# A change to a kernel

A Trainium2 kernel in raw Bass. Each change is traced through the code before it is run; then its result is given, and at the end why.

## The inputs

From the reference program:

~~~python
kernel_name = 'mk_gnn_ffn_d2_gnn_r8_99e1e2'
~~~

The reference program's inputs, by name, type and shape:

~~~text
x: float32 [1250, 512]
src: int32 [20000]
dst: int32 [20000]
L0_gnn_W: float32 [512, 1536]
L0_ffn_gate_w: float32 [512, 8]
L0_ffn_w1: float32 [8, 512, 256]
L0_ffn_w2: float32 [8, 256, 256]
L0_ffn_w3: float32 [8, 256, 512]
L0_ffn_n1: float32 [8, 256]
L0_ffn_n2: float32 [8, 256]
L1_gnn_W: float32 [512, 512]
L1_gnn_b: float32 [512]
L1_gnn_gamma: float32 [512]
L1_gnn_beta: float32 [512]
L1_ffn_w_gating: float32 [512, 6]
L1_ffn_gamma: float32 [512]
L1_ffn_w1: float32 [6, 512, 256]
L1_ffn_w2: float32 [6, 256, 512]
~~~

## The kernel

This version passes the check below. Parts that the changes do not touch are left out, as marked.

~~~python
from contextlib import ExitStack
import concourse.bass as bass
from concourse import mybir
F32 = mybir.dt.float32
BF16 = mybir.dt.bfloat16
I32 = mybir.dt.int32
U32 = mybir.dt.uint32
U16 = mybir.dt.uint16
ALU = mybir.AluOpType
ACT = mybir.ActivationFunctionType
X_AXIS = mybir.AxisListType.X
N, E = 1250, 20000
P, T = 125, 10
D, C = 512, 4
# ... lines 15 to 23 left out
TM = 128
E0, H0, K0 = 8, 256, 2
MT0 = (K0 * N + E0 * (TM - 1)) // TM
E1, H1 = 6, 256
MT1 = (N + E1 * (TM - 1)) // TM
LANES = 3
LN_EPS, RMS_EPS, GATE_EPS = 1e-5, 1e-6, 1e-9
assert E == EP * ET and N == P * T and MT0 % LANES == 0 and MT1 % LANES == 0
assert WIN * EP < 2 ** SHIFT and GEN_WIN * EP < 2 ** SHIFT and ET % GEN_WIN == 0
PIECES = ((0, 512), (512, 1024), (1024, N))
# ... lines 34 to 49 left out
def above_zero(eng, sem, value):
    if not (isinstance(value, int) and value <= 0):
        eng.wait_ge(sem, value)
def gnn_moe_kernel(nc, x, src, dst, L0_gnn_W, L0_ffn_gate_w, L0_ffn_w1, L0_ffn_w2, L0_ffn_w3,
                   L0_ffn_n1, L0_ffn_n2, L1_gnn_W, L1_gnn_b, L1_gnn_gamma, L1_gnn_beta,
                   L1_ffn_w_gating, L1_ffn_gamma, L1_ffn_w1, L1_ffn_w2, out):
    counts_d = nc.dram_tensor("counts_d", (N, N), F32).ap()
    logs_d = nc.dram_tensor("logs_d", (N, N), F32).ap()
    slots0_d = nc.dram_tensor("slots0_d", (MT0 * TM, D), F32).ap()
    slots1_d = nc.dram_tensor("slots1_d", (MT1 * TM, D), F32).ap()
    made0_d = nc.dram_tensor("made0_d", (MT0 * TM, D), F32).ap()
    made1_d = nc.dram_tensor("made1_d", (MT1 * TM, D), F32).ap()
    with ExitStack() as ctx:
# ... lines 63 to 66 left out
        X = sb("X", [P, T, D])
        XN = sb("XN", [P, T, D])
        XT = sb("XT", [128, C, N])
        R_W = sb("R_W", [128, 6144])
        R_B = sb("R_B", [128, 22500])
        R_A = sb("R_A", [128, 7680])
# ... lines 73 to 91 left out
        CT = R_A[0:P, 1900:1900 + N]
        lnCT = R_A[0:P, 3150:3150 + N]
        penalty = R_A[0:P, 4400:4400 + N]
        stage = R_A[0:P, 5650:5650 + N].rearrange("p (i n) -> p i n", i=T)
        idxT = R_B[0:EP, 6300:6300 + 3 * ET].rearrange("p (k t) -> p k t", k=3)
        win = R_B[0:EP, 6800:6800 + 3 * GEN_WIN].rearrange("p (k t) -> p k t", k=3)
        zero_rows = R_B[:, 7000:7512]
        ln_stage = R_B[0:P, 12500:12500 + N].rearrange("p (i n) -> p i n", i=T)
        sumCT = R_B[0:P, 5000:5000 + N]
        W1E = R_B[:, 0:8192].rearrange("p (e n) -> p e n", e=E0)
        W2E = R_B[:, 8192:12288].rearrange("p (e n) -> p e n", e=E0)
        W3E = R_B[:, 14308:22500].rearrange("p (e n) -> p e n", e=E0)
        N1B = R_W[:, 0:2048]
        N2B = R_W[:, 2048:4096]
        WG = R_W[:, 4096:6144].rearrange("p (c n) -> p c n", c=C)
        def lane(off, n):
            return [R_A[:, 2560 * k + off:2560 * k + off + n] for k in range(LANES)]
        xs, xsT, act1, h1n, h2n, hT, ys = (lane(0, 512), lane(512, 512), lane(1024, 256), lane(1280, 256),
                                           lane(1536, 256), lane(1792, 256), lane(2048, 512))
        CS_A = XT[0:P, :, :]
        CS_B = XN[:, :, :].rearrange("p i d -> p (i d)")[:, 0:C * N].rearrange("p (i n) -> p i n", i=C)
        CS_C = R_B[0:P, 10000:10000 + (T - 2 * C) * N].rearrange("p (i n) -> p i n", i=T - 2 * C)
# ... lines 114 to 123 stand in the diff
        rows = [R_A[0:P, D * n:D * n + D] if n < 12 else R_B[0:P, D * (n - 12):D * (n - 12) + D]
                for n in range(K0 * T)]
        count_rows = [R_B[0:P, 14308 + N * k:14308 + N * k + N] for k in range(5)]
        ident = sb("ident", [128, 128])
        zeros_b = sb("zeros_b", [1, 640], BF16)
# ... lines 129 to 137 left out
        inv_in = sb("inv_in", [P, T])
        inv_out = sb("inv_out", [P, T])
# ... lines 140 to 142 left out
        stats = sb("stats", [128, T, 6])
        mv = sb("mv", [128, T, 2])
        rstd = sb("rstd", [128, T])
        half_pow = sb("half_pow", [128, T])
        before = sb("before", [128, 128])
# ... lines 148 to 159 left out
        owner = R_B[0:1, 12288:12288 + 8 * MT0].rearrange("p (t e) -> p t e", e=8)
        owner_f = sb("owner_f", [1, MT0])
        owner_i = sb("owner_i", [1, MT0], I32)
# ... lines 163 to 165 left out
        sq = [R_B[:, 12544 + H0 * k:12544 + H0 * k + H0] for k in range(LANES)]
# ... lines 167 to 169 left out
        def bank(b, rows=128, cols=512, off=0):
            return ps[0:rows, 512 * b + off:512 * b + off + cols]
        normed = [XN[:, i, :] for i in range(T)]
        names = """x_in edges_in w_in wg_in consts zero_made zeros_out
# ... lines 174 to 176 left out
            ct_turned lnct_turned ct_moved lnct_moved counts_out
            dve_chain ln_stat ln_rstd xn_made xt_turned xt_moved v_turned v_moved
            qk_made qk_moved s_made z_made p_made p_turned pt_moved_a pt_moved_v o_made ot_moved ot_turned
            rden_made x_added x_stored
            gate_in w1e_in w2e_in w3e_in nrm_in log_made mask_made rank_made gen_fold
# ... lines 182 to 192 stand in the diff
        def S(n):
            return s[n]
        block = ctx.enter_context(nc.Block())
        count_rows_in = [sem(f"count_rows_in{k}") for k in range(5)]
# ... lines 197 to 204 stand in the diff
            sp.dma_start(raw_idx[:, 1, :], src.rearrange("(q e) -> q e", q=80)).then_inc(S("edges_in"), 16)
            sp.dma_start(X[:, :, :], x.rearrange("(i p) d -> p i d", p=P)).then_inc(S("x_in"), 16)
            sp.dma_start(Wqkv, L0_gnn_W.rearrange("(c p) n -> p c n", c=C)).then_inc(S("w_in"), 16)
            sp.dma_start(gate_w[:, :, :], L0_ffn_gate_w.rearrange("(c p) n -> p c n", c=C)).then_inc(S("gate_in"), 16)
            sp.wait_ge(S("zero_made"), 1)
            for d, n in ((slots0_d, MT0), (slots1_d, MT1)):
                sp.dma_start(d.rearrange("(t p) d -> p t d", p=TM),
                             zero_rows.unsqueeze(1).to_broadcast([TM, n, D])).then_inc(S("zeros_out"), 16)
            def store_counts(b):
                sp.wait_ge(S("ct_moved"), 3 * b + 3)
                sp.dma_start(counts_d[:, bass.ds(b * P, P)].rearrange("(i p) d -> p i d", p=P),
                             stage).then_inc(S("counts_out"), 16)
                sp.wait_ge(S("lnct_moved"), 3 * b + 3)
                sp.dma_start(logs_d[:, bass.ds(b * P, P)].rearrange("(i p) d -> p i d", p=P),
                             ln_stage).then_inc(S("logs_out"), 16)
# ... lines 220 to 225 left out
            sp.wait_ge(S("logs_out"), 16 * T)
# ... lines 227 to 229 left out
            for i in range(T):
                if i > 4:
                    sp.wait_ge(S("deg_out_made"), i - 4)
                sp.dma_start(count_rows[i % 5], counts_d[i * P:i * P + P, :]).then_inc(count_rows_in[i % 5], 16)
            load_logs(2)
            load_logs(3)
            sp.wait_ge(S("deg_out_made"), T)
# ... lines 237 to 242 left out
            for e in range(E0):
                sp.dma_start(W1E[:, e, :].rearrange("p (c n) -> p c n", c=C),
                             L0_ffn_w1[e].rearrange("(c p) n -> p c n", c=C)).then_inc(S("w1e_in"), 16)
# ... lines 246 to 250 left out
            sp.dma_start(WG, L1_gnn_W.rearrange("(c p) n -> p c n", c=C)).then_inc(S("wg_in"), 16)
            def mix_loads(slots, made, groups, ins, turned, outs, moved, meanwhile=None):
                def load(t, k, wait):
                    if wait is not None:
                        sp.wait_ge(turned, wait)
                    sp.dma_start(xs[k][:, :], slots[bass.ds(t * TM, TM), :]).then_inc(ins[k], 16)
                def store(t, k, g):
                    sp.wait_ge(moved, g * LANES + k + 1)
                    sp.dma_start(made[bass.ds(t * TM, TM), :], ys[k][:, :]).then_inc(outs[k], 16)
                for k in range(LANES):
                    load(k, k, None)
                with sp.Fori(0, groups - 1) as g:
                    for k in range(LANES):
                        load(g * LANES + LANES + k, k, g * LANES + k + 1)
                    for k in range(LANES):
                        store(g * LANES + k, k, g)
                if meanwhile is not None:
                    meanwhile()
                for k in range(LANES):
# ... lines 270 to 284 stand in the diff
            for e in range(E1):
                sp.dma_start(W1B[:, e, :].rearrange("p (c n) -> p c n", c=C),
                             L1_ffn_w1[e].rearrange("(c p) n -> p c n", c=C)).then_inc(S("w1b_in"), 16)
            sp.dma_start(GAM1, L1_ffn_gamma.partition_broadcast(128)).then_inc(S("gam_in"), 16)
# ... lines 289 to 300 stand in the diff
            sp.wait_ge(S("out_done"), 16 * T)
            sp.wait_ge(S("zeros_out"), 32)
        @block.tensor
        def _(pe):
            pe.wait_ge(S("consts"), 1)
            pe.wait_ge(S("idx_step"), 5)
            for k in range(3):
                for r in range(2):
                    ins = pe.transpose(bank(6, EP, 80, (2 * k + r) * 80), idx_f[:, k, EP * r:EP * r + EP],
                                       ident[0:80, 0:80])
# ... lines 311 to 315 left out
            for k in range(2):
                ins = pe.matmul(bank(7, 1, T, 320 + 16 * k), spans[:, 6 + k:7 + k], ident[0:T, 0:T],
# ... lines 318 to 360 left out
            with pe.Else():
                pe.nop().then_inc(S("gen_free"), GROUP)
                def general_block(b):
                    for w in range(ET // GEN_WIN):
                        above_zero(pe, S("gen_step"), b * (ET // GEN_WIN) + w)
# ... lines 366 to 369 left out
                    general_block(b)
            pe.end_ifs()
            def route(i, n_exp):
                for c in range(C):
                    ins = pe.matmul(bank(2, P, n_exp, 8 * i), XT[:, c, i * P:i * P + P],
# ... lines 375 to 382 stand in the diff
                        ins = pe.transpose(bank(i % 2, 128, P, c * P), source[i][:, c * 128:c * 128 + 128],
                                           ident[0:P, 0:P])
                    ins.then_inc(S("xt_turned"), 1)
# ... lines 386 to 391 stand in the diff
            pe.wait_ge(S("xt_moved"), T)
            pe.wait_ge(S("lnct_moved"), 3 * T)
            n = 0
            for part in (1, 0):
                for j in range(4):
                    for q, (a, z) in enumerate(PIECES):
                        above_zero(pe, S("qk_moved"), n - 3)
                        for c in range(C):
                            w = part * D + j * 128
                            ins = pe.matmul(bank(2 + n % 4, 128, z - a), Wqkv[:, c, w:w + 128], XT[:, c, a:z],
                                            start=c == 0, stop=c == C - 1)
                        ins.then_inc(S("qk_made"), 1)
                        n += 1
            for i in range(T):
                above_zero(pe, S("v_moved"), i - 1)
                for c in range(C):
                    ins = pe.matmul(bank(i % 2, P), XT[:, c, i * P:i * P + P], Wqkv[:, c, 2 * D:3 * D],
                                    start=c == 0, stop=c == C - 1)
# ... lines 410 to 453 left out
            def turn_output(u):
# ... lines 455 to 457 left out
                pe.transpose(bank(4 + n % 3, P, 128), OT[u % 2], ident[:, :]).then_inc(S("ot_turned"), 1)
# ... lines 459 to 492 left out
            def mix0(g, guard):
# ... lines 494 to 496 left out
                for k in lanes_:
                    pe.wait_ge(xs_in[k], 16 * g + 16)
                    turn_lane(k, 2 * k, xs[k], C, S("xs_turned"))
                for k in lanes_:
# ... lines 501 to 503 left out
                    expert_product(k, 2 * k + 1, xsT[k], W1E, e[k], C, H0, S("h1_made"))
# ... lines 505 to 515 left out
                    turn_lane(k, 2 * k, h2n[k], 2, S("h2_turned"))
                for k in lanes_:
                    pe.wait_ge(S("h2_moved"), g * LANES + k + 1)
                    expert_product(k, 2 * k + 1, hT[k], W3E, e[k], 2, D, S("y_made"))
            mix0(0, False)
# ... lines 521 to 553 stand in the diff
            pe.wait_ge(S("slot1_made"), 1)
            pe.wait_ge(S("w1b_in"), 16 * E1)
            pe.wait_ge(S("w2b_in"), 16 * E1)
            def mix1(g, guard):
                lanes_ = range(LANES)
# ... lines 559 to 565 stand in the diff
                    if guard:
                        pe.wait_ge(S("yy_moved"), g * LANES + k + 1 - LANES)
                    expert_product(k, 2 * k + 1, xsT[k], W1B, e[k], C, H1, S("hh_made"))
                for k in lanes_:
                    pe.wait_ge(S("gg_made"), g * LANES + k + 1)
                    turn_lane(k, 2 * k, act1[k], 2, S("gg_turned"))
                for k in lanes_:
                    pe.wait_ge(S("gg_moved"), g * LANES + k + 1)
                    expert_product(k, 2 * k + 1, hT[k], W2B, e[k], 2, D, S("yy_made"))
            mix1(0, False)
            with pe.Fori(1, MT1 // LANES) as g:
                mix1(g, True)
        @block.scalar
        def _(act):
            act.wait_ge(S("ctl_ready"), 1)
            all_hold = act.value_load(ctl[0:1, T:T + 1], min_val=0, max_val=1)
            def move_packed(b, buf):
                act.wait_ge(S("slots_free"), b * WIN + (WIN + GROUP))
                above_zero(act, S("unpacked_out"), b)
                act.activation(packed, ps[0:P, 1024 * buf:1024 * buf + HALF], ACT.Copy)\
                   .then_inc(S("packed_out"), 1)
            def counts_and_logs(b):
# ... lines 588 to 594 left out
                for q, (a, z) in enumerate(TPIECES):
                    act.wait_ge(S("ct_turned"), 3 * b + q + 1)
                    act.activation(stage[:, a:z, :],
                                   bank(4 + q, P, (z - a) * P).rearrange("p (i n) -> p i n", n=P), ACT.Copy)\
                       .then_inc(S("ct_moved"), 1)
                above_zero(act, S("logs_out"), b * 16)
                for q, (a, z) in enumerate(TPIECES):
                    act.wait_ge(S("lnct_turned"), 3 * b + q + 1)
                    act.activation(ln_stage[:, a:z, :],
                                   bank(4 + q, P, (z - a) * P).rearrange("p (i n) -> p i n", n=P), ACT.Copy)\
# ... lines 605 to 614 left out
                counts_and_logs(T - 1)
            with act.Else():
                counts_and_logs(0)
                with act.Fori(1, T) as b:
                    counts_and_logs(b)
# ... lines 620 to 631 stand in the diff
            for part in (1, 0):
                for j in range(4):
                    for q, (a, z) in enumerate(PIECES):
                        act.wait_ge(S("qk_made"), n + 1)
                        act.activation((KT if part else QT)[:, j, a:z], bank(2 + n % 4, 128, z - a), ACT.Copy,
# ... lines 637 to 643 left out
            def move_block(u, b):
                act.wait_ge(S("p_turned"), BLOCKS * u + b + 1)
                above_zero(act, S("o_made"), u - 1)
                act.activation(PT[u % 2][:, 4 * b:4 * b + 4, :],
                               bank(4 + RING_AT["block", u, b] % 3, P, 4 * P).rearrange("p (i n) -> p i n", n=P),
                               ACT.Copy).then_inc(S("pt_moved_a"), 1)
            def move_output(u):
                act.wait_ge(S("o_made"), u + 1)
                above_zero(act, S("ot_turned"), u - 1)
                act.activation(OT[u % 2], bank(7, 128, P), ACT.Copy).then_inc(S("ot_moved"), 1)
# ... lines 654 to 664 left out
            move_rows(T)
            act.wait_ge(S("gate_step"), 1)
            act.activation(gates[:, 0, :], gates[:, 0, :], ACT.Exp).then_inc(S("gate_exp"), 1)
            def mix0(g):
                lanes_ = range(LANES)
                for k in lanes_:
                    act.wait_ge(S("xs_turned"), g * LANES + k + 1)
                    act.activation(xsT[k], bank(2 * k), ACT.Copy).then_inc(S("xs_moved"), 1)
                for k in lanes_:
                    act.wait_ge(S("h1_made"), g * LANES + k + 1)
                    act.activation(act1[k], bank(2 * k + 1, TM, H0), ACT.Gelu).then_inc(S("g1_made"), 1)
                for k in lanes_:
                    act.wait_ge(S("h1_turned"), g * LANES + k + 1)
                    act.activation(hT[k], bank(2 * k, 128, 256), ACT.Copy).then_inc(S("h1_moved"), 1)
                for k in lanes_:
                    act.wait_ge(S("h2_made"), g * LANES + k + 1)
                    act.activation(act1[k], bank(2 * k + 1, TM, H0), ACT.Gelu).then_inc(S("g2_made"), 1)
                for k in lanes_:
                    act.wait_ge(S("h2_turned"), g * LANES + k + 1)
# ... lines 684 to 701 stand in the diff
                lanes_ = range(LANES)
                for k in lanes_:
                    act.wait_ge(S("z_turned"), g * LANES + k + 1)
                    act.activation(xsT[k], bank(2 * k), ACT.Copy).then_inc(S("z_moved"), 1)
                for k in lanes_:
                    act.wait_ge(S("hh_made"), g * LANES + k + 1)
                    act.activation(act1[k], bank(2 * k + 1, TM, H1), ACT.Gelu).then_inc(S("gg_made"), 1)
                for k in lanes_:
                    act.wait_ge(S("gg_turned"), g * LANES + k + 1)
                    act.activation(hT[k], bank(2 * k, 128, 256), ACT.Copy).then_inc(S("gg_moved"), 1)
            with act.Fori(0, MT1 // LANES) as g:
                mix1(g)
        @block.gpsimd
        def _(pool):
            c = [0]
            def link(ins):
                c[0] += 1
                ins.then_inc(S("pool_chain"), 1)
                pool.wait_ge(S("pool_chain"), c[0])
            pool.memset(zero_rows, 0.0).then_inc(S("zero_made"), 1)
            pool.memset(ident[:, :], 0.0)
# ... lines 723 to 740 left out
            def rstd_all(waited, n, eps, made):
                pool.wait_ge(waited, n)
                link(pool.tensor_scalar(rstd[0:P, :], mv[0:P, :, 1], 1.0, eps, ALU.mult, ALU.add))
                pool.tensor_tensor(rstd[0:P, :], rstd[0:P, :], half_pow[0:P, :], ALU.pow).then_inc(made, 1)
# ... lines 745 to 748 left out
            pool.wait_ge(S("xn_made"), 2 * T)
            for k in range(K0):
                for i in range(T):
                    pool.indirect_dma_start(slots0_d, bass.IndirectOffsetOnAxis(ap=slot[:, k, i:i + 1], axis=0),
                                            XN[:, i, :], None).then_inc(S("rows_out"), 16)
            pool.wait_ge(S("deg_out_made"), T)
# ... lines 755 to 757 left out
            pool.tensor_tensor(inv_out[:, :], inv_out[:, :], half_pow[0:P, :], ALU.pow).then_inc(S("degi_made"), 1)
            def inverse_rms(n, step, made, k):
                pool.wait_ge(step, n)
                pool.tensor_tensor(rms[:, k:k + 1], ssum[:, k:k + 1], half_pow[:, 0:1], ALU.pow).then_inc(made, 1)
# ... lines 762 to 766 left out
            for k in range(LANES):
                pool.wait_ge(y_out[k], 16 * (MT0 // LANES))
            pool.wait_ge(S("y_made"), MT0)
            def rstd_tile(waited, n, i, scale, made):
                r = rstd[0:P, i:i + 1]
                pool.wait_ge(waited, n)
                link(pool.tensor_scalar(r, mv[0:P, i, 1:2], 1.0, LN_EPS, ALU.mult, ALU.add))
                if scale is None:
                    pool.tensor_tensor(r, r, half_pow[0:P, 0:1], ALU.pow).then_inc(made, 1)
                else:
                    link(pool.tensor_tensor(r, r, half_pow[0:P, 0:1], ALU.pow))
                    pool.tensor_tensor(r, r, scale, ALU.mult).then_inc(made, 1)
            for i in range(T + 4):
                if i > 3:
                    n = i - 4
                    rstd_tile(S("ln_stat"), 2 * T + n + 1, n, inv_out[:, n:n + 1], S("ln_rstd"))
                for k in range(K0 if i < T else 0):
                    pool.indirect_dma_start(rows[K0 * i + k], None, made0_d,
# ... lines 785 to 805 stand in the diff
                                        bass.IndirectOffsetOnAxis(ap=slot[:, 0, i:i + 1], axis=0))\
                    .then_inc(rows_in[i], 16)
        @block.vector
        def _(dve):
            c = [0]
            def link(ins):
                c[0] += 1
                ins.then_inc(S("dve_chain"), 1)
                dve.wait_ge(S("dve_chain"), c[0])
# ... lines 815 to 820 left out
            dve.scalar_tensor_tensor(idx_f[:, 1, :], upper, -float(HALF), src_f, ALU.mult, ALU.add)\
               .then_inc(S("idx_step"), 1)
            dve.tensor_scalar(idx_f[:, 2, :], upper, float(2 ** SHIFT - 1), 1.0, ALU.mult, ALU.add)\
# ... lines 824 to 855 left out
            def row_stats(source, i):
                link(dve.bn_stats(stats[0:P, i, :], source[:, i, :]))
                dve.bn_aggr(mv[0:P, i, :], stats[0:P, i, :]).then_inc(S("ln_stat"), 1)
# ... lines 859 to 861 left out
            def layer_norm_rows(n, source, scale=None):
                dve.wait_ge(S("ln_rstd"), n)
                for i in range(T):
                    if scale is None:
                        dve.tensor_scalar(XN[:, i, :], source[:, i, :], mv[0:P, i, 0:1], rstd[0:P, i:i + 1],
                                          ALU.subtract, ALU.mult).then_inc(S("xn_made"), 1)
# ... lines 868 to 882 left out
            def floor_one(b):
                dve.wait_ge(S("ct_made"), b + 1)
                dve.tensor_scalar(lnCT, CT, 1.0, None, ALU.max).then_inc(S("max_made"), 1)
                dve.tensor_scalar(penalty, CT, 0.5, NEG, ALU.is_lt, ALU.mult).then_inc(S("pen_made"), 1)
            def log_counts(b):
                dve.wait_ge(S("ln_made"), b + 1)
                dve.wait_ge(S("pen_made"), b + 1)
                dve.tensor_tensor(lnCT, lnCT, penalty, ALU.add).then_inc(S("lnct_made"), 1)
            def hot_group(g0, w0, hot, free):
                for k in range(GROUP):
                    dve.wait_ge(free, g0 + k + 1)
                    dve.tensor_scalar(oh_dst[:, k, :], iota_dst, win[:, 0, w0 + k:w0 + k + 1], None, ALU.is_equal)
                    dve.tensor_scalar(oh_src[:, k, :], iota_src, win[:, 1, w0 + k:w0 + k + 1],
                                      win[:, 2, w0 + k:w0 + k + 1], ALU.is_equal, ALU.mult).then_inc(hot, 1)
# ... lines 897 to 921 left out
            with dve.Else():
                NW = ET // GEN_WIN
                with dve.Fori(0, T) as b:
                    for w in range(NW):
# ... lines 926 to 940 left out
                        else:
                            dve.tensor_tensor(sumCT, sumCT, unpacked, ALU.add).then_inc(S("gen_fold"), 1)
# ... lines 943 to 951 left out
            for i in range(T):
# ... lines 953 to 955 left out
                dve.tensor_copy(XN[:, i, :], bank(i % 2, P)).then_inc(S("v_moved"), 1)
# ... lines 957 to 979 left out
            def inverse_den(u):
# ... lines 981 to 985 left out
                dve.scalar_tensor_tensor(rden[:, two], neg_max[:, two], -0.1 * NEG, rden[:, two],
                                         ALU.is_lt, ALU.mult).then_inc(S("rden_made"), 1)
            def add_output(u):
# ... lines 989 to 992 left out
                for h in range(2):
                    xa = X[:, i, (2 * j + h) * DH:(2 * j + h) * DH + DH]
                    dve.scalar_tensor_tensor(xa, bank(4 + n % 3, P, DH, h * DH),
                                             rden[:, 2 * (u % 2) + h:2 * (u % 2) + h + 1], xa,
                                             ALU.mult, ALU.add).then_inc(S("x_added"), 1)
            def out_degree(i):
                dve.wait_ge(count_rows_in[i % 5], 16 * (i // 5) + 16)
                dve.tensor_reduce(deg_out[:, i:i + 1], count_rows[i % 5], X_AXIS, ALU.add)\
                   .then_inc(S("deg_out_made"), 1)
# ... lines 1002 to 1039 left out
            dve.tensor_tensor(gates[:, 0, :], top[:, :, 1], top[:, :, 0], ALU.subtract).then_inc(S("gate_step"), 1)
# ... lines 1041 to 1081 left out
            def mix0(g):
# ... lines 1083 to 1093 left out
                for k in lanes_:
                    n = g * LANES + k + 1
                    dve.wait_ge(S("rms_made"), n)
                    dve.scalar_tensor_tensor(h1n[k], act1[k], rms[:, k:k + 1], N1B[:, bass.ds(e[k] * H0, H0)],
                                             ALU.mult, ALU.mult).then_inc(S("n1_made"), 1)
# ... lines 1099 to 1106 left out
                for k in lanes_:
                    n = g * LANES + k + 1
                    dve.wait_ge(S("rms2_made"), n)
                    dve.scalar_tensor_tensor(h2n[k], act1[k], rms[:, k:k + 1], N2B[:, bass.ds(e[k] * H0, H0)],
                                             ALU.mult, ALU.mult).then_inc(S("h2_scaled"), 1)
                    dve.wait_ge(S("h2_scaled"), n)
                    dve.tensor_tensor(h2n[k], h2n[k], h1n[k], ALU.add).then_inc(S("n2_made"), 1)
                for k in lanes_:
                    n = g * LANES + k + 1
                    dve.wait_ge(S("y_made"), n)
                    above_zero(dve, y_out[k], g * 16)
                    dve.tensor_copy(ys[k], bank(2 * k + 1)).then_inc(S("y_moved"), 1)
            mix0(0)
            with dve.Fori(1, MT0 // LANES) as g:
                mix0(g)
            def add_rows(i, n, gate, nth):
                dve.scalar_tensor_tensor(X[:, i, :], rows[n], gate, X[:, i, :],
                                         ALU.mult, ALU.add).then_inc(S("rows_added"), 1)
                dve.wait_ge(S("rows_added"), nth)
            def rows_over_root(i):
                dve.wait_ge(S("ln_rstd"), 2 + i + 1)
                dve.tensor_scalar(HS[i], X[:, i, :], mv[0:P, i, 0:1], rstd[0:P, i:i + 1],
                                  ALU.subtract, ALU.mult).then_inc(S("hs_made"), 1)
            for i in range(T):
                dve.wait_ge(rows_in[i], 16 * K0)
                for k in range(K0):
                    add_rows(i, K0 * i + k, gates[:, 2 + k, i:i + 1], K0 * i + k + 1)
                row_stats(X, i)
                if i:
                    rows_over_root(i - 1)
# ... lines 1137 to 1184 stand in the diff
               .then_inc(S("g1_step"), 1)
            dve.wait_ge(S("g1_step"), 1)
            two_best()
            link(dve.tensor_copy(pick[:, :, :], top_i[:, :, 0:2]))
            dve.tensor_tensor(mask[:, 0, :, :], iota_b, pick[:, :, 0:1].to_broadcast([P, T, 8]),
                              ALU.is_equal).then_inc(S("log1_top"), 1)
            dve.tensor_tensor(logits[:, :, 0:E1], logits[:, :, 0:E1], top[:, :, 0:1].to_broadcast([P, T, E1]),
                              ALU.subtract).then_inc(S("g1_step"), 1)
            link(dve.tensor_tensor(gates[:, 1, :], top[:, :, 1], top[:, :, 0], ALU.subtract))
            dve.tensor_copy(logits[:, :, 6:7], gates[:, 1, :].unsqueeze(2)).then_inc(S("g1_step"), 1)
            dve.wait_ge(S("g1_exp"), 1)
            link(dve.tensor_reduce(gates[:, 0, :], logits[:, :, 0:E1], X_AXIS, ALU.add))
            link(dve.reciprocal(gates[:, 2, :], gates[:, 0, :]))
            dve.wait_ge(S("log1_top"), 1)
            link(dve.tensor_scalar(mask[:, 1, :, :], mask[:, 0, :, :], -1.0, 1.0, ALU.mult, ALU.add))
            link(dve.tensor_tensor(mask[:, 1, :, 0:E1], mask[:, 1, :, 0:E1], logits[:, :, 0:E1], ALU.mult))
            link(dve.tensor_reduce(gates[:, 1, :], mask[:, 1, :, 0:E1], X_AXIS, ALU.max))
            link(dve.tensor_tensor(gates[:, 1, :], gates[:, 1, :], gates[:, 2, :], ALU.mult))
            link(dve.tensor_tensor(gates[:, 1, :], gates[:, 1, :], gates[:, 2, :], ALU.add))
            link(dve.tensor_scalar(gates[:, 1, :], gates[:, 1, :], GATE_EPS, None, ALU.add))
            link(dve.reciprocal(gates[:, 3, :], gates[:, 1, :]))
            link(dve.tensor_tensor(gates[:, 0, :], gates[:, 2, :], gates[:, 3, :], ALU.mult))
            dve.wait_ge(S("rank1_made"), 1)
            slots_of([mask[:, 0, :, :]], MT1, E1, S("slot1_made"))
# ... lines 1209 to 1215 stand in the diff
                mix1(g)
            for i in range(T):
                dve.wait_ge(rows_in[i], 16 * (K0 + 1))
                add_rows(i, i, gates[:, 0, i:i + 1], K0 * T + i + 1)
                dve.nop().then_inc(S("x_stored"), 1)
# ... lines 1221 to 1223 left out
_OUTS = [((N, D), "float32")]
# ... lines 1225 to 1241 left out
~~~

## The check

Each version is built for the chip and then run in the instruction-level simulator with its race detector on. The run must end, and the outputs must be finite and agree with the reference within bounds. A version can fail by a data race, a semaphore race, a deadlock, NaN or inf, wrong values, a read of memory that it has not written, or a refusal by the build. The simulator fills memory that was never written with NaN and refuses most reads of bytes that still belong to an earlier tile.

## Change 1, to the kernel above

~~~diff
--- before.py
+++ after.py
@@ -114,10 +114,9 @@
         counts_of = [part[:, i, :] for part, n in ((CS_A, C), (CS_B, C), (CS_C, T - 2 * C)) for i in range(n)]
         HS = [R_B[0:P, 12544 + D * i:12544 + D * i + D] for i in range(T)]
         BIAS, GAMMA, BETA = (R_B[:, 6144 + 512 * k:6656 + 512 * k] for k in range(3))
-        AGG = [R_A[0:P, 512 * k:512 * k + 512] for k in range(2)]
-        AGT = [R_A[:, 1024 + 512 * k:1536 + 512 * k].rearrange("p (c n) -> p c n", c=C) for k in range(2)]
-        HG = [R_A[0:P, 2048 + 512 * k:2560 + 512 * k] for k in range(2)]
-        XM = [R_W[0:P, D * i:D * i + D] for i in range(8)] + [R_A[0:P, 3072 + D * k:3072 + D * k + D] for k in range(2)]
+        AGT = R_A[:, 0:C * N].rearrange("p (c n) -> p c n", c=C)
+        HG = [R_B[0:P, 18688 + D * k:18688 + D * k + D] for k in range(3)]
+        XM = [R_W[0:P, D * i:D * i + D] for i in range(8)] + [R_B[0:P, 20224 + D * k:20224 + D * k + D] for k in range(2)]
         W1B = R_B[:, 0:6144].rearrange("p (e n) -> p e n", e=E1)
         GAM1 = R_B[:, 7680:8192]
         W2B = R_B[:, 12544:18688].rearrange("p (e n) -> p e n", e=E1)
@@ -182,11 +181,11 @@
             slot_made gate_step gate_exp rows_out xs_in0 xs_in1 xs_in2 xs_turned xs_moved h1_made g1_made
             ss_made rms_step rms_made n1_made h1_turned h1_moved h2_made g2_made ss2_made rms2_step
             rms2_made h2_scaled n2_made h2_turned h2_moved y_made y_moved y_out0 y_out1 y_out2
-            counts_in logs_out vec_in hs_made agg_made agg_moved agg_turned agt_moved hg_made hg_biased
+            counts_in0 counts_in1 counts_in2 logs_out vec_in hs_made agg_made agt_moved hg_made hg_biased
             hg_stat hg_rstd hg_shift hg_gelu
-            gate1_in w1b_in w2b_in gam_in log1_made g1_step g1_exp rank1_made deg_out_made
-            log1_top slot1_made rows1_out z_in0 z_in1 z_in2 z_turned z_moved hh_made gg_made gg_turned
-            gg_moved yy_made yy_moved yy_out0 yy_out1 yy_out2
+            unit_rms xg_made gate1_in w1b_in w2b_in gam_in log1_made g1_step g1_exp rank1_made deg_out_made
+            log1_top slot1_made rows1_out z_turned z_moved hh_made gg_made gg_turned
+            gg_moved yy_made yy_moved
             out_done pool_chain rows_added degi_made"""
         s = {n: sem(n) for n in names.split()}
         rows_in = [sem(f"rows_in{k}") for k in range(T)]
@@ -197,8 +196,7 @@
         logs_in = [sem("logs_in0"), sem("logs_in1")]
         xs_in = [s["xs_in0"], s["xs_in1"], s["xs_in2"]]
         y_out = [s["y_out0"], s["y_out1"], s["y_out2"]]
-        z_in = [s["z_in0"], s["z_in1"], s["z_in2"]]
-        yy_out = [s["yy_out0"], s["yy_out1"], s["yy_out2"]]
+        G0 = MT0 // LANES
         @block.sync
         def _(sp):
             sp.dma_start(raw_idx[:, 0, :], dst.rearrange("(q e) -> q e", q=80)).then_inc(S("edges_in"), 16)
@@ -270,15 +268,15 @@
                     store((groups - 1) * LANES + k, k, groups - 1)
             sp.wait_ge(S("log_made"), 1)
             sp.wait_ge(S("counts_out"), 16 * T)
-            sp.dma_start(CS_A, counts_d[0:C * P, :].rearrange("(i p) d -> p i d", p=P)).then_inc(S("counts_in"), 16)
+            sp.dma_start(CS_A, counts_d[0:C * P, :].rearrange("(i p) d -> p i d", p=P)).then_inc(S("counts_in0"), 16)
             sp.wait_ge(S("rows_out"), 16 * K0 * T)
             def load_counts():
                 sp.dma_start(CS_B, counts_d[C * P:2 * C * P, :].rearrange("(i p) d -> p i d", p=P))\
-                  .then_inc(S("counts_in"), 16)
+                  .then_inc(S("counts_in1"), 16)
             mix_loads(slots0_d, made0_d, MT0 // LANES, xs_in, S("xs_turned"), y_out, S("y_moved"), load_counts)
             sp.wait_ge(S("y_made"), MT0)
-            sp.wait_ge(rows_in[T // 2], 16 * K0)
-            sp.dma_start(CS_C, counts_d[2 * C * P:N, :].rearrange("(i p) d -> p i d", p=P)).then_inc(S("counts_in"), 16)
+            sp.wait_ge(rows_in[T - 1], 16 * K0)
+            sp.dma_start(CS_C, counts_d[2 * C * P:N, :].rearrange("(i p) d -> p i d", p=P)).then_inc(S("counts_in2"), 16)
             for v, dest in ((L1_gnn_b, BIAS), (L1_gnn_gamma, GAMMA), (L1_gnn_beta, BETA)):
                 sp.dma_start(dest, v.partition_broadcast(128)).then_inc(S("vec_in"), 16)
             sp.wait_ge(S("agg_made"), 1)
@@ -289,12 +287,12 @@
             sp.wait_ge(S("log_made"), 1)
             sp.dma_start(gate_w[:, :, 0:E1], L1_ffn_w_gating.rearrange("(c p) n -> p c n", c=C))\
               .then_inc(S("gate1_in"), 16)
-            sp.wait_ge(S("agg_made"), T)
+            sp.wait_ge(S("agg_made"), 3 * C)
             for e in range(E1):
                 sp.dma_start(W2B[:, e, :].rearrange("p (c n) -> p c n", c=2),
                              L1_ffn_w2[e].rearrange("(c p) n -> p c n", c=2)).then_inc(S("w2b_in"), 16)
             sp.wait_ge(S("rows1_out"), 16 * T)
-            mix_loads(slots1_d, made1_d, MT1 // LANES, z_in, S("z_turned"), yy_out, S("yy_moved"))
+            mix_loads(slots1_d, made1_d, MT1 // LANES, xs_in, S("z_turned"), y_out, S("yy_moved"))
             for i in range(T):
                 sp.wait_ge(S("x_stored"), i + 1)
                 sp.dma_start(out[P * i:P * i + P, :], X[:, i, :]).then_inc(S("out_done"), 16)
@@ -375,8 +373,8 @@
                                     gate_w[:, c, 0:n_exp], start=c == 0, stop=c == C - 1,
                                     skip_group_check=True)
                 return ins
-            def turn_rows(made0, n0, source, n_exp=0):
-                for i in range(T):
+            def row_turner(made0, n0, source, n_exp=0):
+                def turn_row(i):
                     pe.wait_ge(S("xn_made"), made0 + i + 1)
                     above_zero(pe, S("xt_moved"), n0 + i - 1 if i > 1 else n0)
                     for c in range(C):
@@ -386,6 +384,11 @@
                     if n_exp and i:
                         pe.wait_ge(S("xt_moved"), n0 + i)
                         route(i - 1, n_exp)
+                return turn_row
+            def turn_rows(made0, n0, source, n_exp=0):
+                turn_row = row_turner(made0, n0, source, n_exp)
+                for i in range(T):
+                    turn_row(i)
             pe.wait_ge(S("w_in"), 16)
             pe.wait_ge(S("packed_out"), T)
             turn_rows(0, 0, normed)
@@ -521,33 +524,44 @@
             with pe.Fori(1, MT0 // LANES) as g:
                 mix0(g, True)
             pe.wait_ge(S("y_moved"), MT0)
-            pe.wait_ge(S("counts_in"), 48)
-            pe.wait_ge(S("hs_made"), T)
+            def aggregate(i, c, piece, b):
+                a, z = piece
+                return pe.matmul(bank(b, 128, z - a), HS[i][:, c * 128:c * 128 + 128], counts_of[i][:, a:z],
+                                 start=i == 0, stop=i == T - 1)
+            for i in range(T):
+                pe.wait_ge(S("hs_made"), i + 1)
+                if i % C == 0:
+                    pe.wait_ge(S(f"counts_in{i // C}"), 16)
+                for n in range(2):
+                    for c in range(C):
+                        ins = aggregate(i, c, PIECES[n], C * n + c)
+                        if i == T - 1:
+                            ins.then_inc(S("agg_made"), 1)
+            def aggregate_rest(c):
+                pe.wait_ge(S("agt_moved"), c + 1)
+                for i in range(T):
+                    ins = aggregate(i, c, PIECES[2], c)
+                ins.then_inc(S("agg_made"), 1)
+            def project(j):
+                pe.wait_ge(S("agt_moved"), C + 1 + j if j < 4 else 2 * C if j < 8 else 3 * C)
+                above_zero(pe, S("hg_biased"), j - 3)
+                for c in range(C):
+                    ins = pe.matmul(bank(4 + j % 4, P), AGT[:, c, j * P:j * P + P], WG[:, c, :],
+                                    start=c == 0, stop=c == C - 1)
+                ins.then_inc(S("hg_made"), 1)
             pe.wait_ge(S("wg_in"), 16)
-            def project(j):
-                b = j % 2
-                pe.wait_ge(S("agg_moved"), j + 1)
-                above_zero(pe, S("agt_moved"), j - 1)
-                for c in range(C):
-                    ins = pe.transpose(bank(2 + b, 128, P, c * P), AGG[b][:, c * 128:c * 128 + 128],
-                                       ident[0:P, 0:P])
-                ins.then_inc(S("agg_turned"), 1)
-                pe.wait_ge(S("agt_moved"), j + 1)
-                above_zero(pe, S("hg_biased"), j - 1)
-                for c in range(C):
-                    ins = pe.matmul(bank(4 + b, P), AGT[b][:, c, 0:P], WG[:, c, :], start=c == 0, stop=c == C - 1)
-                ins.then_inc(S("hg_made"), 1)
-            for j in range(T):
-                above_zero(pe, S("agg_moved"), j - 1)
-                for i in range(T):
-                    ins = pe.matmul(bank(j % 2, P), counts_of[i][:, j * P:j * P + P], HS[i],
-                                    start=i == 0, stop=i == T - 1)
-                ins.then_inc(S("agg_made"), 1)
-                if j:
-                    project(j - 1)
-            project(T - 1)
+            project(0)
+            for j in range(1, 5):
+                project(j)
+                aggregate_rest(j - 1)
             pe.wait_ge(S("gate1_in"), 16)
-            turn_rows(2 * T, 2 * T, XM, E1)
+            turn_next = row_turner(2 * T, 2 * T, XM, E1)
+            for j in range(5, T):
+                project(j)
+                pe.wait_ge(S("agt_moved"), 3 * C)
+                turn_next(j - 5)
+            for j in range(T - 5, T):
+                turn_next(j)
             pe.wait_ge(S("xt_moved"), 3 * T)
             route(T - 1, E1).then_inc(S("log1_made"), 1)
             rank(S("log1_top"), 1, mask[:, 0, :, :].rearrange("p i e -> p (i e)"), S("rank1_made"))
@@ -559,7 +573,7 @@
                 e = [pe.value_load(owner_i[0:1, bass.ds(g * LANES + k, 1)], min_val=0, max_val=E1 - 1)
                      for k in lanes_]
                 for k in lanes_:
-                    pe.wait_ge(z_in[k], 16 * g + 16)
+                    pe.wait_ge(xs_in[k], 16 * g + (16 * G0 + 16))
                     turn_lane(k, 2 * k, xs[k], C, S("z_turned"))
                 for k in lanes_:
                     pe.wait_ge(S("z_moved"), g * LANES + k + 1)
@@ -620,12 +634,17 @@
                 act.wait_ge(S("gen_free"), T * ET + GROUP)
                 act.nop().then_inc(S("packed_out"), T)
             act.end_ifs()
-            def move_rows(n0):
-                for i in range(T):
+            def row_mover(n0):
+                def move_row(i):
                     act.wait_ge(S("xt_turned"), n0 + i + 1)
                     act.activation(XT[:, :, i * P:i * P + P],
                                    bank(i % 2, 128, C * P).rearrange("p (c n) -> p c n", c=C), ACT.Copy)\
                        .then_inc(S("xt_moved"), 1)
+                return move_row
+            def move_rows(n0):
+                move_row = row_mover(n0)
+                for i in range(T):
+                    move_row(i)
             move_rows(0)
             act.wait_ge(S("zeros_out"), 32)
             n = 0
@@ -684,18 +703,28 @@
                     act.activation(hT[k], bank(2 * k, 128, 256), ACT.Copy).then_inc(S("h2_moved"), 1)
             with act.Fori(0, MT0 // LANES) as g:
                 mix0(g)
+            def move_aggregate(n, c):
+                a, z = PIECES[n]
+                act.wait_ge(S("agg_made"), C * n + c + 1)
+                if n == 0 and c == 0:
+                    act.wait_ge(S("hs_made"), T)
+                act.activation(AGT[:, c, a:z], bank(C * n + c if n < 2 else c, 128, z - a), ACT.Copy)\
+                   .then_inc(S("agt_moved"), 1)
+            def hidden_gelu(j):
+                act.wait_ge(S("hg_shift"), j + 1)
+                act.activation(HG[j % 3], HG[j % 3], ACT.Gelu).then_inc(S("hg_gelu"), 1)
+            for n in range(2):
+                for c in range(C):
+                    move_aggregate(n, c)
+            move_next = row_mover(2 * T)
             for j in range(T):
-                b = j % 2
-                act.wait_ge(S("agg_turned"), j + 1)
-                act.activation(AGT[b][:, :, 0:P],
-                               bank(2 + b, 128, C * P).rearrange("p (c n) -> p c n", c=C), ACT.Copy)\
-                   .then_inc(S("agt_moved"), 1)
-                if j:
-                    act.wait_ge(S("hg_shift"), j)
-                    act.activation(HG[1 - b], HG[1 - b], ACT.Gelu).then_inc(S("hg_gelu"), 1)
-            act.wait_ge(S("hg_shift"), T)
-            act.activation(HG[1], HG[1], ACT.Gelu).then_inc(S("hg_gelu"), 1)
-            move_rows(2 * T)
+                hidden_gelu(j)
+                if j < C:
+                    move_aggregate(2, j)
+                if j > 4:
+                    move_next(j - 5)
+            for j in range(T - 5, T):
+                move_next(j)
             act.wait_ge(S("g1_step"), 3)
             act.activation(logits[:, :, 0:E1], logits[:, :, 0:E1], ACT.Exp).then_inc(S("g1_exp"), 1)
             def mix1(g):
@@ -785,21 +814,25 @@
                                             bass.IndirectOffsetOnAxis(ap=slot[:, k, i:i + 1], axis=0))\
                         .then_inc(rows_in[i], 16)
             def next_norms(j):
-                rstd_tile(S("ln_stat"), 3 * T + 2 * j + 1, j, None, S("ln_rstd"))
-                rstd_tile(S("ln_stat"), 3 * T + 2 * j + 2, j, None, S("ln_rstd"))
+                rstd_tile(S("ln_stat"), 3 * T + j + 1, j, None, S("ln_rstd"))
+                r, q = rstd[0:P, j:j + 1], inv_out[:, j:j + 1]
+                pool.wait_ge(S("ln_rstd"), 2 + T + j + 1)
+                link(pool.tensor_tensor(q, mv[0:P, j, 1:2], r, ALU.mult))
+                link(pool.tensor_tensor(q, q, r, ALU.mult))
+                link(pool.tensor_scalar(q, q, 1.0, LN_EPS, ALU.mult, ALU.add))
+                pool.tensor_tensor(q, q, half_pow[0:P, 0:1], ALU.pow).then_inc(S("unit_rms"), 1)
             for j in range(T):
-                if j > 1:
-                    next_norms(j - 2)
                 rstd_tile(S("hg_stat"), j + 1, j, None, S("hg_rstd"))
-            next_norms(T - 2)
+                if j:
+                    next_norms(j - 1)
             next_norms(T - 1)
             pool.wait_ge(S("slot1_made"), 1)
-            pool.wait_ge(S("xn_made"), 4 * T)
+            pool.wait_ge(S("xg_made"), T)
             for i in range(T):
                 pool.indirect_dma_start(slots1_d, bass.IndirectOffsetOnAxis(ap=slot[:, 0, i:i + 1], axis=0),
                                         XN[:, i, :], None).then_inc(S("rows1_out"), 16)
             for k in range(LANES):
-                pool.wait_ge(yy_out[k], 16 * (MT1 // LANES))
+                pool.wait_ge(y_out[k], 16 * (G0 + MT1 // LANES))
             pool.wait_ge(S("yy_made"), MT1)
             for i in range(T):
                 pool.indirect_dma_start(rows[i], None, made1_d,
@@ -1137,48 +1170,49 @@
             rows_over_root(T - 1)
             dve.wait_ge(S("degi_made"), 1)
             dve.wait_ge(S("vec_in"), 48)
-            def finish(j):
-                b = j % 2
+            def add_bias(j):
                 dve.wait_ge(S("hg_made"), j + 1)
-                dve.tensor_tensor(HG[b], bank(4 + b, P), BIAS[0:P, :], ALU.add).then_inc(S("hg_biased"), 1)
+                dve.scalar_tensor_tensor(HG[j % 3], bank(4 + j % 4, P), inv_in[:, j:j + 1], BIAS[0:P, :],
+                                         ALU.mult, ALU.add).then_inc(S("hg_biased"), 1)
                 dve.wait_ge(S("hg_biased"), j + 1)
-                link(dve.bn_stats(stats[0:P, j, :], HG[b]))
+                link(dve.bn_stats(stats[0:P, j, :], HG[j % 3]))
                 dve.bn_aggr(mv[0:P, j, :], stats[0:P, j, :]).then_inc(S("hg_stat"), 1)
+            def scale_shift(j):
                 dve.wait_ge(S("hg_stat"), j + 1)
+                link(dve.scalar_tensor_tensor(HG[j % 3], HG[j % 3], mv[0:P, j, 0:1], GAMMA[0:P, :],
+                                              ALU.subtract, ALU.mult))
                 dve.wait_ge(S("hg_rstd"), j + 1)
-                link(dve.tensor_scalar(HG[b], HG[b], mv[0:P, j, 0:1], rstd[0:P, j:j + 1], ALU.subtract, ALU.mult))
-                link(dve.tensor_tensor(HG[b], HG[b], GAMMA[0:P, :], ALU.mult))
-                dve.tensor_tensor(HG[b], HG[b], BETA[0:P, :], ALU.add).then_inc(S("hg_shift"), 1)
+                dve.scalar_tensor_tensor(HG[j % 3], HG[j % 3], rstd[0:P, j:j + 1], BETA[0:P, :],
+                                         ALU.mult, ALU.add).then_inc(S("hg_shift"), 1)
             def add_layer(j):
                 dve.wait_ge(S("hg_gelu"), j + 1)
-                link(dve.tensor_tensor(X[:, j, :], X[:, j, :], HG[j % 2], ALU.add))
+                link(dve.tensor_tensor(X[:, j, :], X[:, j, :], HG[j % 3], ALU.add))
                 row_stats(X, j)
-                dve.wait_ge(S("ln_rstd"), 2 + T + 2 * j + 1)
+            def unit_rows(j):
+                dve.wait_ge(S("ln_rstd"), 2 + T + j + 1)
                 dve.tensor_scalar(XM[j], X[:, j, :], mv[0:P, j, 0:1], rstd[0:P, j:j + 1],
                                   ALU.subtract, ALU.mult).then_inc(S("xn_made"), 1)
+            def scaled_rows(j):
+                dve.wait_ge(S("unit_rms"), j + 1)
                 dve.wait_ge(S("xn_made"), 2 * T + j + 1)
-                link(dve.bn_stats(stats[0:P, j, :], XM[j]))
-                dve.bn_aggr(mv[0:P, j, :], stats[0:P, j, :]).then_inc(S("ln_stat"), 1)
-            for j in range(T):
-                dve.wait_ge(S("agg_made"), j + 1)
-                above_zero(dve, S("agg_turned"), j - 1)
-                dve.tensor_scalar(AGG[j % 2], bank(j % 2, P), inv_in[:, j:j + 1], None, ALU.mult)\
-                   .then_inc(S("agg_moved"), 1)
-                if j:
-                    if j > 2:
-                        add_layer(j - 3)
-                    finish(j - 1)
-            add_layer(T - 3)
-            finish(T - 1)
-            add_layer(T - 2)
-            add_layer(T - 1)
-            dve.wait_ge(S("agg_made"), T)
-            dve.wait_ge(S("ln_rstd"), 2 + 3 * T)
-            dve.wait_ge(S("gam_in"), 16)
-            for i in range(T):
-                link(dve.tensor_scalar(XN[:, i, :], XM[i], mv[0:P, i, 0:1], rstd[0:P, i:i + 1],
-                                       ALU.subtract, ALU.mult))
-                dve.tensor_tensor(XN[:, i, :], XN[:, i, :], GAM1[0:P, :], ALU.mult).then_inc(S("xn_made"), 1)
+                if j == 0:
+                    dve.wait_ge(S("agg_made"), 3 * C)
+                    dve.wait_ge(S("gam_in"), 16)
+                dve.scalar_tensor_tensor(XN[:, j, :], XM[j], inv_out[:, j:j + 1], GAM1[0:P, :],
+                                         ALU.mult, ALU.mult).then_inc(S("xg_made"), 1)
+            for j in range(T + 2):
+                if j < T:
+                    add_bias(j)
+                if j > 1:
+                    unit_rows(j - 2)
+                if j < T:
+                    scale_shift(j)
+                if 1 <= j <= T:
+                    add_layer(j - 1)
+                if j > 4:
+                    scaled_rows(j - 5)
+            for j in range(T - 3, T):
+                scaled_rows(j)
             dve.wait_ge(S("log1_made"), 1)
             link(dve.memset(logits[:, :, :], -3.0e38))
             dve.tensor_copy(logits[:, :, 0:E1], bank(2, P, 8 * T).rearrange("p (i e) -> p i e", e=8)[:, :, 0:E1])\
@@ -1209,7 +1243,7 @@
             def mix1(g):
                 for k in range(LANES):
                     dve.wait_ge(S("yy_made"), g * LANES + k + 1)
-                    above_zero(dve, yy_out[k], g * 16)
+                    dve.wait_ge(y_out[k], g * 16 + 16 * G0)
                     dve.tensor_copy(ys[k], bank(2 * k + 1)).then_inc(S("yy_moved"), 1)
             mix1(0)
             with dve.Fori(1, MT1 // LANES) as g:
~~~

### Trace

1. Hunks in order.
   - AGT becomes R_A 0:5000. HG is three slots at R_B 18688:20224. XM[8:10] moves to R_B 20224:21248. AGG is gone.
   - `counts_in` splits in three. `unit_rms` and `xg_made` are new. `z_in`/`yy_out` give way to reused `xs_in`/`y_out` offset by G0.
   - SP: the CS_C load waits on `rows_in[T - 1]`; W2B waits on `agg_made` 12.
   - PE: the aggregate is produced transposed in banks 0-7, then `project` uses banks 4-7, with the turns interleaved.
   - ACT: `move_aggregate`, Gelu and row moves interleave.
   - Pool: `next_norms` derives the second norm into inv_out.
   - DVE: new pipeline `add_bias`/`unit_rows`/`scale_shift`/`add_layer`/`scaled_rows`.

2. Buffers: does AGT (R_A 0:5000) overwrite rows 0-9 (R_A 0:5120) while DVE still reads them? The first `move_aggregate` does `act.wait_ge(S("hs_made"), T)`; `hs_made` 10 follows every `add_rows` on DVE. That closes the overlap. R_A's mix1 lanes reload only after `rows1_out`, which needs `xg_made` 10, hence every `project` finished.

3. HG and XM[8:10] lie inside W3E (14308:22500). W3E's last reader is the layer-0 `y_made` matmul, long before `hg_made`. HS ends at 12544+5120=17664 and W2B at 18688, so both clear HG. XM[0:8] is R_W 0:4096 and WG is 4096:6144: disjoint. Some buffer declarations are left out, so an unseen tenant of 18688:21248 cannot be excluded.

4. Does W1B (R_B 0:6144), loaded at `agg_made` 1, hit rows 12-19 (R_B 0:4096)? The first `agg_made` is attached at i=9, after `hs_made` 10, so these rows are consumed. BIAS/GAMMA/BETA sit at 6144:7680 and GAM1 at 7680:8192. W2B covers HS and waits for 12 `agg_made`, the last matmul that reads HS.

5. Aggregate algebra: lhsT = HS[i][125,128], rhs = counts[i][125, a:z], output [128, z-a], summed over i. That is the transposed old product. Pieces of 512, 512 and 226 fp32 columns each fit a bank. The eight interleaved groups are in eight different banks, so one group's start does not clear another's bits, which per the Trainium skill's PSUM page are cleared by bank and quadrant. `counts_in{i // C}` at i=0,4,8 gives 0,1,2, matching CS_A (0-3), CS_B (4-7) and CS_C (8-9).

6. Are all eight banks free at the start? PE waits `y_moved` 27; mix0 uses banks 0-5, and its ACT reads of even banks were awaited as `h2_moved`. Banks 6 and 7 were last used before mix0; their readers are partly left out.

7. ACT increments `agt_moved`: 1-4 for piece 0, 5-8 for piece 1 (banks 4-7), 9-12 for piece 2.
   - project(0) waits 5: piece 0 is complete and bank 4 is read.
   - project(3) waits 8: bank 7 is free, columns 375:500.
   - project(4) takes columns 500:625, waits 8, and needs `hg_biased` 1 for bank 4.
   - project(7) ends at column 1000.
   - project(8) takes 1000:1125 and waits 12.
   - project(9) needs `hg_biased` 6, so project(5)'s bank 5 has been read.
   All reads are covered.

8. aggregate_rest(c) reuses bank c after `agt_moved` c+1 and raises `agg_made` to 9+c; ACT waits `C * n + c + 1` = 9+c. Turns use banks 0 and 1 and route uses bank 2; PE first waits `agt_moved` 12, so piece 2 has left them.

9. Could XT be overwritten by `move_next` while CS_A, the same bytes, is still an operand? turn_next(0) follows aggregate_rest(3) on PE, and the Trainium skill's tensor engine page states that matmuls complete in program order. `xt_turned` therefore follows the last CS_A read. For CS_B inside XN, scaled_rows(0) waits `agg_made` 12.

10. Deadlock, DVE against Pool. DVE trip j: add_bias(j), unit_rows(j-2), scale_shift(j), add_layer(j-1) and, for j > 4, scaled_rows(j-5). Pool trip j: rstd_tile(j), next_norms(j-1). scale_shift(j) needs Pool past next_norms(j-2), which needs add_layer(j-2) on DVE trip j-1: earlier. unit_rows(j-2) needs next_norms(j-2), on Pool trip j-1, whose `hg_stat` j came from add_bias(j-1). At j=10, unit_rows(8) needs Pool trip 9; at j=11, unit_rows(9) needs the final next_norms(9), after add_layer(9) at j=10. No cycle.

11. PE against ACT. ACT trip 0: Gelu(0), then move_aggregate(2,0), which needs aggregate_rest(0) after project(1). Trip 3 needs project(4), which needs `agt_moved` 8, raised before trip 0, and `hg_biased` 1. PE at j=5 waits 12, met by ACT trip 3. ACT trip 5: Gelu(5), then move_next(0); PE runs project(5), then turn_next(0), which needs unit_rows(0) from DVE trip 2. turn_next(4) waits `xt_moved` 24 at the end, i.e. move_next(3) on ACT trip 8; project(9) already precedes it. scaled_rows(0) on DVE trip 5 needs `agg_made` 12, before project(5). It too is satisfied.

12. SP's later wait for `rows_in[9]`: Pool issues row 9 after rstd for n=5, needing row_stats(5) on DVE, which comes after rows_over_root(3) and depends on nothing that SP issues after this wait. No cycle.

13. Counts: `ln_rstd` reaches 2+T before layer 1, then one per j: `2 + T + j + 1` fits. `ln_stat` starts at 3T and now rises once per add_layer: `3 * T + j + 1` fits. `xn_made` gains ten to 3T; Pool moved to `xg_made`.

14. Do mv, stats and rstd collide between the two norms of one j? row_stats(X, j) overwrites mv[j] after scale_shift awaited `hg_rstd` j+1, so Pool has read it. Pool rewrites rstd[j] only after that `ln_stat`. HG[j%3] is reused at add_bias(j), after add_layer(j-3) on trip j-2. The links and the waits on `hg_biased`, `hg_stat`, `xn_made` and `ln_rstd` cover the same-engine read-after-writes.

15. Arithmetic: var(XM)=var·r², so q=(var·r²+LN_EPS)^-0.5 is the old second rstd, and the dropped mean of XM is about zero. Scaling by inv_in after WG commutes with the product. scale_shift gives (h-mean)·gamma·rstd+beta, unchanged. `scalar_tensor_tensor` has one PSUM tensor input in add_bias, which is legal; inv_out's earlier use as a Pool scale is finished.

16. Reused semaphores: MT0=27, so G0=9; MT1=15, five trips. Layer 0 leaves `xs_in[k]`=144 and `y_out[k]`=144. mix1 waits 160+16g; the DVE copy waits 144+16g; Pool waits 224. Each lane's increments stay sequential through `z_turned` and `yy_moved`.

17. No fault was found. The riskiest access is AGT over the gathered rows, closed by `act.wait_ge(S("hs_made"), T)`; next is bank sharing in `project`, closed by its `agt_moved` thresholds. The residual doubt is the left-out declarations. The forecast is a pass.

Verdict before the run: it passes the check (chance of passing: 84 in 100).

### Result

The version passed the check. It also gave the right result on a Trainium2 chip.

## Why change 1 passed

A near version failed with a semaphore race:

~~~text
SemaphoreRace: PE (I-5152) waits for semaphore $195 counts_in >= 16, which can be met by SP (I-145) (incremented it to 16) and also by SP (I-217) (incremented it to 32): on hardware the wait may pass after either.
~~~

From that version to this one (the hunks that bear on the fault; 5 others are left out):

~~~diff
--- before.py
+++ after.py
@@ -182,9 +182,9 @@
             ss_made rms_step rms_made n1_made h1_turned h1_moved h2_made g2_made ss2_made rms2_step
             rms2_made h2_scaled n2_made h2_turned h2_moved y_made y_moved y_out0 y_out1 y_out2
-            counts_in logs_out vec_in hs_made agg_made agt_moved hg_made hg_biased
+            counts_in0 counts_in1 counts_in2 logs_out vec_in hs_made agg_made agt_moved hg_made hg_biased
             hg_stat hg_rstd hg_shift hg_gelu
             unit_rms xg_made gate1_in w1b_in w2b_in gam_in log1_made g1_step g1_exp rank1_made deg_out_made
-            log1_top slot1_made rows1_out z_in0 z_in1 z_in2 z_turned z_moved hh_made gg_made gg_turned
-            gg_moved yy_made yy_moved yy_out0 yy_out1 yy_out2
+            log1_top slot1_made rows1_out z_turned z_moved hh_made gg_made gg_turned
+            gg_moved yy_made yy_moved
             out_done pool_chain rows_added degi_made"""
         s = {n: sem(n) for n in names.split()}
@@ -270,13 +269,13 @@
             sp.wait_ge(S("log_made"), 1)
             sp.wait_ge(S("counts_out"), 16 * T)
-            sp.dma_start(CS_A, counts_d[0:C * P, :].rearrange("(i p) d -> p i d", p=P)).then_inc(S("counts_in"), 16)
+            sp.dma_start(CS_A, counts_d[0:C * P, :].rearrange("(i p) d -> p i d", p=P)).then_inc(S("counts_in0"), 16)
             sp.wait_ge(S("rows_out"), 16 * K0 * T)
             def load_counts():
                 sp.dma_start(CS_B, counts_d[C * P:2 * C * P, :].rearrange("(i p) d -> p i d", p=P))\
-                  .then_inc(S("counts_in"), 16)
+                  .then_inc(S("counts_in1"), 16)
             mix_loads(slots0_d, made0_d, MT0 // LANES, xs_in, S("xs_turned"), y_out, S("y_moved"), load_counts)
             sp.wait_ge(S("y_made"), MT0)
             sp.wait_ge(rows_in[T - 1], 16 * K0)
-            sp.dma_start(CS_C, counts_d[2 * C * P:N, :].rearrange("(i p) d -> p i d", p=P)).then_inc(S("counts_in"), 16)
+            sp.dma_start(CS_C, counts_d[2 * C * P:N, :].rearrange("(i p) d -> p i d", p=P)).then_inc(S("counts_in2"), 16)
             for v, dest in ((L1_gnn_b, BIAS), (L1_gnn_gamma, GAMMA), (L1_gnn_beta, BETA)):
                 sp.dma_start(dest, v.partition_broadcast(128)).then_inc(S("vec_in"), 16)
@@ -533,5 +532,5 @@
                 pe.wait_ge(S("hs_made"), i + 1)
                 if i % C == 0:
-                    pe.wait_ge(S("counts_in"), 16 * (i // C) + 16)
+                    pe.wait_ge(S(f"counts_in{i // C}"), 16)
                 for n in range(2):
                     for c in range(C):
@@ -560,4 +559,5 @@
             for j in range(5, T):
                 project(j)
+                pe.wait_ge(S("agt_moved"), 3 * C)
                 turn_next(j - 5)
             for j in range(T - 5, T):
~~~

The place most easily broken is the early start of the aggregate. The old kernel waited `counts_in` 48, the sum of all three loads, so the order in which they landed did not matter. The new loop takes HS[0] as soon as `hs_made` is 1 and needs to know which count load has landed. The line that keeps this right is `pe.wait_ge(S(f"counts_in{i // C}"), 16)`, with one semaphore per load.

The near version kept one semaphore and waited `16 * (i // C) + 16`. The message shows PE's wait for `counts_in` >= 16 being met by I-145, which made it 16, or by I-217, which made it 32. Likely these are the CS_A and CS_B loads. SP issues CS_B without waiting for CS_A to land, so a partial total does not name a load. The Trainium skill's DMA page states the same rule: two DMAs in flight on one semaphore can fill the count before the first has landed.

The other differing lines include a second guard: `pe.wait_ge(S("agt_moved"), 3 * C)` before `turn_next(j - 5)`, which keeps the turns and `route` in banks 0-2 behind ACT's reads of the last aggregate pieces there. The message does not name it; its absence was not run alone.

The trace in hindsight. The forecast was right. Step 5 decided it only in part: it maps i=0, 4, 8 to the three semaphores and the right buffers, but does not say why a shared count would fail. Step 8 closes the bank hazard with `agt_moved` 12. Recounted: `agg_made` 8+4=12; G0=27/3=9; 16*9=144; PE's first wait 160; Pool's last 16*(9+5)=224.

Steps 3 and 6 rested partly on left-out declarations and readers; the pass settles those doubts for the checker, and the right result on the chip agrees.

To carry over. When a wait for the total of several DMAs is split into waits for each part, check that every part has its own semaphore or that the next DMA is issued only after the earlier one has landed.
